# A change to a kernel

A Trainium2 kernel in raw Bass. Each change is traced through the code before it is run; then its result is given, and at the end why.

## The inputs

The reference program's inputs, by name, type and shape:

~~~text
dense_ctx: float32 [1024, 16]
ids: int32 [1024, 32]
tbl_0: float32 [1250, 64]
tbl_1: float32 [12500, 64]
tbl_2: float32 [12500, 64]
tbl_3: float32 [1250, 64]
tbl_4: float32 [125000, 64]
tbl_5: float32 [1250, 64]
tbl_6: float32 [1000, 64]
tbl_7: float32 [12500, 64]
tbl_8: float32 [12500, 64]
tbl_9: float32 [1250, 64]
tbl_10: float32 [12500, 64]
tbl_11: float32 [1250, 64]
tbl_12: float32 [125000, 64]
tbl_13: float32 [125000, 64]
tbl_14: float32 [1000, 64]
tbl_15: float32 [1000, 64]
tbl_16: float32 [12500, 64]
tbl_17: float32 [1000, 64]
tbl_18: float32 [12500, 64]
tbl_19: float32 [1000, 64]
tbl_20: float32 [12500, 64]
tbl_21: float32 [1000, 64]
tbl_22: float32 [1250, 64]
tbl_23: float32 [1000, 64]
tbl_24: float32 [1250, 64]
tbl_25: float32 [1250, 64]
tbl_26: float32 [1000, 64]
tbl_27: float32 [1000, 64]
tbl_28: float32 [1250, 64]
tbl_29: float32 [1000, 64]
tbl_30: float32 [1000, 64]
tbl_31: float32 [1000, 64]
W_top1: float32 [512, 512]
b_top1: float32 [512]
W_top2: float32 [512, 256]
b_top2: float32 [256]
W_top3: float32 [256, 1]
L0_rec_kernel: float32 [64, 496, 64]
~~~

## The kernel

This version passes the check below. Lines that stand in the diff are not repeated here, as marked.

~~~python
import numpy as np
import concourse.bass as bass
from concourse import mybir
from contextlib import ExitStack
BATCH, FIELDS, EMBED, DENSE = 1024, 32, 64, 16
PAIRS = FIELDS * (FIELDS - 1) // 2
HID1, HID2 = 512, 256
P = 128
TILES = FIELDS // 2
# ... lines 10 to 39 stand in the diff
FIELD_AT = list(range(FIELDS))
for here, there in ((4, 14), (5, 15), (7, 17), (8, 19), (9, 21)):
    FIELD_AT[here], FIELD_AT[there] = there, here
FRONT = (2, 3, 4, 0, 1)
PRODUCTS, FIRST_SMALL = 3, 4
BY_PRODUCT = range(PRODUCTS)
SPLIT = ((0, 112), (112, PART))
BY_VECTOR = 5
BY_SCALAR = CHUNKS - BY_VECTOR
def tile_at(m):
    b, tile = divmod(m, TILES)
    return b, FRONT[tile] if b == 0 and tile < len(FRONT) else tile
def rows_needed(b, tile):
# ... lines 53 to 91 stand in the diff
        self.done.append(self.now)
        self.copied = self.now + COPY
# ... lines 94 to 119 stand in the diff
    with ExitStack() as ctx:
        def sb(name, shape, dt=f32):
            return ctx.enter_context(nc.sbuf_tensor(name, shape, dt))
        def pb(name, shape):
# ... lines 124 to 138 stand in the diff
        y_sb = sb("y_sb", [P, BATCH // 4])
        ids_sb = sb("ids_sb", [P, BATCH // P * FIELDS], u32)
        ident = sb("ident", [P, P])
        row_number = sb("row_number", [P, CHUNKS])
        sel = sb("sel", [P, 62])
        w1_sb, w2_sb = rows[:, :, 0:P], rows[:, 0:HID1 * HID2 // P // P, P:2 * P]
        def cols_of(b):
            return slice(b * SIZE, (b + 1) * SIZE)
# ... lines 147 to 153 stand in the diff
        id_numbers = prod_flat[0:PART, (PRING - PRODUCTS) * 2 * SIZE:].rearrange("p (t h n) -> p t h n", t=PRODUCTS, h=2)
        def h1T(g, cols):
            return k_flat[:, g * BATCH + cols.start:g * BATCH + cols.stop]
        def h2T(g, cols):
            return k_flat[:, (4 + g) * BATCH + cols.start:(4 + g) * BATCH + cols.stop]
        u_ps = pb("u_ps", [P, URING, 2, SIZE])
        t_ps = pb("t_ps", [P, SIZE])
        z_ps = pb("z_ps", [P, SIZE])
        id_ps = u_ps[0:PART, URING - 1]
        def h_ps(n):
            return u_ps[:, n % 6 // 2, n % 2, :]
        def place_of(m):
            return z_ps if m in BY_PRODUCT and m % 2 == 0 else t_ps
        ids_in, ident_zero, ident_ready = sem("ids_in"), sem("ident_zero"), sem("ident_ready")
        row_number_ready, ones_by_dve, ones_by_act, distance_ready = sem("row_number_ready"), sem("ones_by_dve"), sem("ones_by_act"), sem("distance_ready")
        small_ids_in, small_table_in = sem("small_ids_in"), [sem(f"small_table_in{t}") for t in range(PRODUCTS)]
        one_line_ready, one_row_ready, ids_copied, id_row_ready, ids_spread = sem("one_line_ready"), sem("one_row_ready"), sem("ids_copied"), sem("id_row_ready"), sem("ids_spread")
        sel_zero, sel_ready = sem("sel_zero"), sem("sel_ready")
        gathered = [sem(f"gathered{s}") for s in range(LANES)]
# ... lines 173 to 182 stand in the diff
            nc.gpsimd.memset(ident[:], 0.0).then_inc(ident_zero, 1)
            pool.wait_ge(ident_zero, 1)
            nc.gpsimd.affine_select(out=ident[:], in_=ident[:], compare_op=ALU.not_equal, fill=1.0, base=0,
                                    pattern=[[-1, P]], channel_multiplier=1).then_inc(ident_ready, 1)
            nc.gpsimd.iota(row_number[:], [[1, CHUNKS]], base=0, channel_multiplier=CHUNKS,
                           allow_small_or_imprecise_dtypes=True).then_inc(row_number_ready, 1)
            pool.wait_ge(ids_in, 16)
            for m in range(LOOKED_UP):
# ... lines 191 to 206 stand in the diff
        @block.sync
        def _(sp):
            sp.dma_start(ids_sb[:], ids).then_inc(ids_in, 16)
            sp.dma_start(small_ids, first_ids).then_inc(small_ids_in, 16)
# ... lines 211 to 218 stand in the diff
                b, d = SELFS[n]
                tile = DOUBLES[d][0]
# ... lines 221 to 250 stand in the diff
        @block.scalar
        def _(act):
            def rows_out(m):
# ... lines 254 to 262 stand in the diff
            def copy_ids(t):
                act.wait_ge(ids_spread, 2 * t + 2)
                nc.scalar.activation(id_numbers[:, t], id_ps, ACT.Copy).then_inc(ids_copied, 1)
            def make_ones(t):
                for c in range(BY_VECTOR, CHUNKS):
                    nc.scalar.activation(ones[t % 2][c], id_numbers[:, t], ACT.Abs, scale=-1.0, bias=row_number[0:PART, c:c + 1]).then_inc(distance_ready, 1)
                for c in range(BY_VECTOR, CHUNKS):
                    act.wait_ge(distance_ready, t * BY_SCALAR + c - BY_VECTOR + 1)
                    nc.scalar.activation(ones[t % 2][c], ones[t % 2][c], ACT.Relu, scale=-1.0, bias=1.0).then_inc(ones_by_act, 1)
            for t in range(2):
                copy_ids(t)
            for t in range(2):
                act.wait_ge(ids_copied, t + 1)
                make_ones(t)
                if t == 0:
                    copy_ids(2)
# ... lines 279 to 294 stand in the diff
                act.wait_ge(h1_ps_ready, n + 1)
                nc.scalar.activation(h1T(m, cols), h_ps(n), ACT.Relu, bias=b1_sb[:, m:m + 1]).then_inc(h1_ready, 1)
            for n in range(8):
                h1_out(n)
            for n in range(4):
                m, cols = n % 2, slice(n // 2 * 512, (n // 2 + 1) * 512)
                act.wait_ge(h2_ps_ready, n + 1)
                nc.scalar.activation(h2T(m, cols), h_ps(8 + n), ACT.Relu, bias=b2_sb[:, m:m + 1]).then_inc(h2_ready, 1)
            act.wait_ge(y_ps_ready, 1)
            nc.scalar.activation(y_sb[0:97, :], h_ps(12)[0:97, 0:(BATCH // 4)], ACT.Copy).then_inc(y_ready, 1)
        @block.vector
# ... lines 306 to 311 stand in the diff
            nc.vector.memset(sel[0:EMBED, 30:31], 1.0).then_inc(sel_ready, 1)
            nc.vector.memset(sel[EMBED:P, 31:32], 1.0).then_inc(sel_ready, 1)
            dve.wait_ge(small_ids_in, 16)
            for t in range(PRODUCTS):
                part = slice(2 * SIZE * t, 2 * SIZE * (t + 1))
                nc.vector.tensor_copy(id_row[:, part], small_ids[:, part]).then_inc(id_row_ready, 1)
            dve.wait_ge(row_number_ready, 1)
            for t in range(PRODUCTS):
                dve.wait_ge(ids_copied, t + 1)
                if t >= 2:
# ... lines 322 to 341 stand in the diff
                if count and n >= URING:
# ... lines 343 to 353 stand in the diff
                if t > 0:
                    pe.wait_ge(ids_copied, t)
                for h in range(2):
                    first = SIZE * (2 * t + h)
                    nc.tensor.matmul(id_ps[:, h], one_row[:], id_row[:, first:first + SIZE], start=True, stop=True).then_inc(ids_spread, 1)
            def look_up(m):
                pe.wait_ge(small_table_in[m], 16 * 2 * len(SPLIT))
                if m >= 2:
                    pe.wait_ge(rows_ready, m - 1)
                for c in range(CHUNKS):
                    if c < BY_VECTOR:
                        pe.wait_ge(ones_by_dve, m * BY_VECTOR + c + 1)
                    else:
                        pe.wait_ge(ones_by_act, m * BY_SCALAR + c - BY_VECTOR + 1)
                    for h in range(2):
# ... lines 369 to 376 stand in the diff
                    pe.wait_ge(prod_ready, n - URING + 1)
                pe.wait_ge(rows_ready, rows_needed(b, tile_of(d)))
                if DOUBLES[d][1] is not None:
# ... lines 380 to 406 stand in the diff
            fill(0, 4)
# ... lines 408 to 415 stand in the diff
                        look_up(m)
# ... lines 417 to 431 stand in the diff
                m, cols = n % 4, slice(n // 4 * 512, (n // 4 + 1) * 512)
                for r in range(ZROWS):
# ... lines 434 to 444 stand in the diff
                h1_product(n)
            pe.wait_ge(w2_in, 16)
            for n in range(4):
                m, cols = n % 2, slice(n // 2 * 512, (n // 2 + 1) * 512)
                pe.wait_ge(h1_ready, max(4 * (n // 2 + 1), n + 3))
                for g in range(HID1 // P):
                    op = nc.tensor.matmul(h_ps(8 + n), w2_sb[:, g * (HID2 // P) + m, :], h1T(g, cols), start=g == 0, stop=g == HID1 // P - 1)
                op.then_inc(h2_ps_ready, 1)
            pe.wait_ge(small_in, 48)
            for g in range(HID2 // P):
                for k in range(4):
                    if k % 2 == 0:
                        pe.wait_ge(h2_ready, k + g + 1)
                    op = nc.tensor.matmul(h_ps(12)[32 * k:32 * k + 1, 0:(BATCH // 4)], w3_sb[:, g:g + 1], h2T(g, slice(k * (BATCH // 4), (k + 1) * (BATCH // 4))),
                                          start=g == 0, stop=g == HID2 // P - 1)
            op.then_inc(y_ps_ready, 1)
def kernel(**inputs):
    import concourse.bacc as bacc
    from concourse.bass_utils import run_bass_kernel_spmd
    nc = bacc.Bacc("TRN2", target_bir_lowering=False, num_devices=1)
    arrays = {}
    def dram(name, a):
        a = np.ascontiguousarray(a)
        arrays[name] = a
        return nc.dram_tensor(name, a.shape, mybir.dt.from_np(a.dtype), kind="ExternalInput").ap()
# ... lines 470 to 478 stand in the diff
                    if double[1] is not None:
                        tile, s = double[side]
                        moves, other = FIELD_AT[2 * tile + bank], FIELD_AT[2 * s + half]
                    else:
# ... lines 483 to 497 stand in the diff
            dram("w3", np.asarray(inputs["W_top3"]).reshape(-1, P).T)]
    out = nc.dram_tensor("out", (1, BATCH), mybir.dt.float32, kind="ExternalOutput").ap()
    tower(nc, *args, out)
    r = run_bass_kernel_spmd(nc, [arrays], core_ids=[0])
    return r.results[0]["out"].reshape(BATCH, 1)
~~~

## The check

Each version is built for the chip and then run in the instruction-level simulator with its race detector on. The run must end, and the outputs must be finite and agree with the reference within bounds. A version can fail by a data race, a semaphore race, a deadlock, NaN or inf, wrong values, a read of memory that it has not written, or a refusal by the build. The simulator fills memory that was never written with NaN and refuses most reads of bytes that still belong to an earlier tile.

## Change 1, to the kernel above

~~~diff
--- before.py
+++ after.py
@@ -10,30 +10,37 @@
 SIZE = 512
 BLOCKS = BATCH // SIZE
 SUBS = SIZE // P
-DOUBLES = []
+K_ORDER = []
 for tile in range(TILES):
-    DOUBLES += [((tile, s), (tile, s + 1)) for s in range(0, tile - 1, 2)]
+    K_ORDER += [((tile, s), (tile, s + 1)) for s in range(0, tile - 1, 2)]
     if tile % 4 == 3:
-        DOUBLES.append(((tile - 2, tile - 3), (tile, tile - 1)))
+        K_ORDER.append(((tile - 2, tile - 3), (tile, tile - 1)))
     if tile % 8 == 7:
-        DOUBLES.append((tile, None))
+        K_ORDER.append((tile, None))
+NK = len(K_ORDER)
+IN_PASSES = [((tile, 0), (tile, 1)) for tile in range(2, TILES)]
+DOUBLES = [double for double in K_ORDER if double not in IN_PASSES]
 ND = len(DOUBLES)
-SLOTS = 16
-ZROWS = -(-ND // SLOTS)
-PIECES = 2 * ND * BLOCKS
-assert ND == 62 and ZROWS == 4 and 8 * (ZROWS * SLOTS - ND) == DENSE
+SLOTS, ZROWS = 16, 4
+NP = len(IN_PASSES) // 2 * SUBS
+SUMS = 16
+assert NK == 62 and ND == (ZROWS - 1) * SLOTS and NP == 28 and len(IN_PASSES) * 8 + DENSE == P
+def k_of(d):
+    return K_ORDER.index(DOUBLES[d])
 def self_tile(tile, bank, half, side):
     return tile - 7 + 4 * side + 2 * bank + half
 def z_row(d, bank, half, side):
     return d // SLOTS, 32 * (2 * side + bank) + 2 * (d % SLOTS) + half
-def dense_row(n):
-    return 32 * (n // 4) + 28 + n % 4
+def pass_row(tile, bank, field):
+    return 8 * (tile - 2) + 4 * bank + field
 def tile_of(d):
     return DOUBLES[d][0] if DOUBLES[d][1] is None else DOUBLES[d][1][0]
-URING, PRING, RING, LANES = 3, 8, 8, 8
+def pass_of(j):
+    return 2 + 2 * (j // SUBS), j % SUBS
+URING, PRING, CRING, RING, LANES = 3, 6, 3, 4, 8
 BURST = 4
 def sums_behind(n):
-    return range(max(0, n // 2 - 3), n // 2 - 1) if n % BURST == BURST - 1 else range(0)
+    return range(max(0, n // 2 - 2), n // 2) if n % BURST == 1 else range(0)
 LOOKED_UP = BLOCKS * TILES
 SMALL, CHUNKS = 1000, 8
 PART = SMALL // CHUNKS
@@ -53,39 +60,52 @@
     return b * TILES + max(tile + 1, len(FRONT) if b == 0 else 0)
 def lane_count(m):
     return 32 * SUBS * (m // LANES + (m % LANES not in BY_PRODUCT))
-AHEAD = 7
-def pieces_in_front(m, part):
-    return max(0, (2 * SUBS * (m - AHEAD) + part) * 2 * ND // (2 * SUBS * TILES))
-K_FIRST = [min(d for d, double in enumerate(DOUBLES) if (double[1] or double)[0] == tile) for tile in range(2, TILES)] + [ND]
+IN_TURN = [m for m in range(LOOKED_UP) if tile_at(m)[1] >= 2 and m not in BY_PRODUCT]
+def tiles_in_front(m):
+    place = IN_TURN.index(m) if m in IN_TURN else 0
+    return max(0, m - LANES + 1, IN_TURN[place - RING] + 1 if place >= RING else 0)
+AHEAD = 46
+def pieces_in_front(m):
+    return max(0, (2 * SUBS * m - AHEAD) * (2 * ND + NP) // (2 * SUBS * TILES))
+PAUSES = {4: 1, 5: 3}
+K_FIRST = [min(d for d, double in enumerate(K_ORDER) if (double[1] or double)[0] == tile) for tile in range(2, TILES)] + [NK]
 K_AFTER_TILE = [max(0, tile - 2) for tile in range(2, TILES)]
 START, GATHER, LANDING = 3.2, 1.25, 2.35
-PIECE, SUM, TURN, TRANSPOSE, COPY, FILL, PRODUCT = 0.87, 0.87, 0.17, 0.66, 0.8, 0.23, 7.0
+PIECE, SUM, TURN, TRANSPOSE, COPY, FOLD, FILL, PRODUCT = 0.87, 0.87, 0.17, 0.66, 0.8, 0.83, 0.23, 7.0
 class Plan:
     def __init__(self):
-        self.before, self.behind, self.sums, self.fill = [], [], [], [0] * LOOKED_UP
-        self.now, self.copied, self.issued, self.there, self.done, self.here, self.through = 5.5, 0, START, [], [], [], [0]
-        while len(self.before) < PIECES:
+        self.order, self.before, self.behind, self.added, self.sums, self.folded = [], [], [], [], [], []
+        self.fill = [0] * LOOKED_UP
+        self.now, self.copied, self.issued, self.there, self.done, self.here = 6.5, 0, START, [], [], []
+        self.open, self.passes, self.summed, self.folds, self.pieces, self.through, self.marks = [], 0, [], 0, 0, [0], [(0, 0, 0)]
+        while self.pieces < BLOCKS * 2 * ND:
             self.step()
+        while self.open:
+            self.add_sums(SUMS, 0)
     def landed(self, m):
         while len(self.there) <= m:
             n = len(self.there)
             if n in BY_PRODUCT:
                 self.there.append(0)
                 continue
-            self.issued = max(self.issued, self.done[n - RING] if n >= RING else 0, self.through[pieces_in_front(n, 0)]) + 2 * SUBS * GATHER
+            self.issued = max(self.issued, self.done[tiles_in_front(n) - 1] if tiles_in_front(n) else 0, self.through[pieces_in_front(n)]) + 2 * SUBS * GATHER
             self.there.append(self.issued - GATHER + LANDING)
         return self.there[m]
     def next_there(self):
         return self.landed(len(self.done))
     def left(self):
-        n = len(self.before)
-        while n < PIECES and rows_needed(n // (2 * ND), tile_of(n // 2 % ND)) <= len(self.done):
+        n = self.pieces
+        while n < BLOCKS * 2 * ND and rows_needed(n // (2 * ND), tile_of(n // 2 % ND)) <= len(self.done):
             n += 1
-        return n - len(self.before)
+        return n - self.pieces
+    def pass_there(self):
+        b, j = divmod(self.passes, NP)
+        return b < BLOCKS and len(self.open) < CRING and rows_needed(b, pass_of(j)[0] + 1) <= len(self.done)
     def transpose(self, into):
         m = len(self.done)
         if self.next_there() > self.now:
-            self.fill[m] = int(0.8 * (self.next_there() - self.now) / FILL)
+            if m < len(FRONT):
+                self.fill[m] = int(0.8 * (self.next_there() - self.now) / FILL)
             self.now = self.next_there()
         into.append(m)
         self.now += PRODUCT if m in BY_PRODUCT else TURN + TRANSPOSE
@@ -94,26 +114,80 @@
     def step(self):
         left, more = self.left(), len(self.done) < LOOKED_UP
         if more and (left == 0 or left == 1 and len(self.done) < TILES):
+            if self.next_there() > self.now and self.pass_there():
+                self.add_pass()
+                return
             self.transpose(self.here)
-            if not self.left():
-                return
+            if left == 0:
+                if self.left() and self.pass_there():
+                    self.add_pass()
+                if len(self.done) < TILES or not self.left():
+                    return
         self.add_piece()
-    def add_piece(self):
-        n = len(self.before)
-        if self.left() and rows_needed(n // (2 * ND), tile_of(n // 2 % ND)) == len(self.done):
-            self.now = max(self.now, self.copied)
+    def append(self, what):
+        self.order.append(what)
         self.before.append(self.here)
         self.here = []
         self.behind.append([])
-        self.sums.append(sums_behind(n))
+        self.added.append(range(0))
+        self.sums.append([])
+        self.folded.append(None)
         self.now += PIECE
         self.through.append(self.now + PIECE)
-        if n % BURST == BURST - 1:
+        self.mark()
+        self.add_sums(6 if len(self.open) == CRING or self.pieces >= BLOCKS * 2 * ND - ND else 4, 2)
+    def mark(self, added=0):
+        self.marks.append((self.now, len(self.order), added or self.marks[-1][2]))
+    def in_front(self, m, part):
+        first, last = (next(mark[0] for mark in self.marks if mark[1] == n * (2 * ND + NP)) for n in (1, BLOCKS))
+        due = first + (last - first) / (2 * SUBS * (LOOKED_UP - TILES)) * (2 * SUBS * (m - TILES) - AHEAD + part)
+        return max(mark for mark in self.marks if mark[0] <= max(0, due))
+    def add_piece(self):
+        n = self.pieces
+        b, p = divmod(n, 2 * ND)
+        if self.left() and rows_needed(b, tile_of(p // 2)) == len(self.done):
+            self.now = max(self.now, self.copied)
+        self.append((b, p, None))
+        self.pieces += 1
+        if n % BURST == 1:
+            if self.pass_there():
+                self.add_pass()
+            if self.pass_there() and len(self.open) < 2:
+                self.add_pass()
             if len(self.done) < LOOKED_UP and self.next_there() <= self.now - 1.5:
                 self.transpose(self.behind[-1])
-            self.now += SUM * len(self.sums[-1]) + 2 * TURN
+            self.added[-1] = sums_behind(n)
+            self.now += TURN
+            for double in self.added[-1]:
+                self.now += SUM
+                self.mark(double + 1)
+            self.now += TURN
+            if self.summed and len(self.order) > self.summed[0] + 3:
+                self.summed.pop(0)
+                self.folded[-1] = self.folds
+                self.folds += 1
+                self.now += FOLD
+    def add_pass(self):
+        b, j = divmod(self.passes, NP)
+        self.append((b, None, j))
+        self.open.append([len(self.order) - 1, b, j, 0])
+        self.passes += 1
+    def add_sums(self, count, distance):
+        while count > 0 and self.open and self.open[0][0] <= len(self.order) - 1 - distance and self.open[0][1] <= self.folds:
+            n, b, j, first = self.open[0]
+            end = min(SUMS, first + count)
+            count -= end - first
+            self.sums[-1].append((b, j, first, end))
+            self.open[0][3] = end
+            if end == SUMS:
+                self.open.pop(0)
+                if j == NP - 1:
+                    self.summed.append(len(self.order))
 PLAN = Plan()
+AT = {what: n for n, what in enumerate(PLAN.order)}
+PIECES = len(PLAN.order)
 SELFS = [(b, d) for b in range(BLOCKS) for d in range(ND) if DOUBLES[d][1] is None]
+assert PIECES == len(AT) == BLOCKS * (2 * ND + NP) and PLAN.folds == BLOCKS
 def tower(nc, ids, first_ids, tables, kern, dense, w1, b1, w2, b2, w3, out):
     f32, f32r, u32 = mybir.dt.float32, mybir.dt.float32r, mybir.dt.uint32
     ALU, ACT = mybir.AluOpType, mybir.ActivationFunctionType
@@ -124,15 +198,19 @@
             return ctx.enter_context(nc.psum_tensor(name, shape, f32))
         def sem(name):
             return ctx.enter_context(nc.semaphore(name))
-        k_sb = sb("k_sb", [P, ND, 2, P])
+        k_sb = sb("k_sb", [P, NK, 2, P])
         rows = sb("rows", [P, TILES, BATCH])
         nat = sb("nat", [P, RING, SUBS, P])
-        with nc.sbuf_tensor("id_row", [1, 2 * SIZE * PRODUCTS], f32r) as id_row, nc.sbuf_tensor("one_row", [1, PART], f32r) as one_row:
+        nat01 = sb("nat01", [P, BLOCKS, SUBS, 2, P])
+        with nc.sbuf_tensor("id_row", [1, 2 * SIZE * PRODUCTS], f32r) as id_row:
             pass
         prod = sb("prod", [P, PRING, 2, SIZE])
+        pass_prod = sb("pass_prod", [P, CRING, 2, 2, 2 * P])
+        z_nat = sb("z_nat", [P, SUBS, P])
         zT = sb("zT", [P, ZROWS, BATCH])
+        with nc.sbuf_tensor("one_row", [1, PART], f32r) as one_row:
+            pass
         by_self = sb("by_self", [P, 2, 2, SIZE])
-        dense_T = sb("dense_T", [P, BATCH])
         w3_sb = sb("w3_sb", [P, HID2 // P])
         b1_sb = sb("b1_sb", [P, HID1 // P])
         b2_sb = sb("b2_sb", [P, HID2 // P])
@@ -147,7 +225,7 @@
         k_flat = k_sb.rearrange("p d s n -> p (d s n)")
         prod_flat = prod.rearrange("p r b n -> p (r b n)")
         small = [zT[0:PART, t, SIZE * h:SIZE * (h + 1)].rearrange("p (c n) -> p c n", c=CHUNKS) for t in range(PRODUCTS) for h in range(2)]
-        last_of_k = k_flat[0:PART, (ND - 32) * 2 * P:].rearrange("p (c h n) -> p c h n", c=CHUNKS, h=2)
+        last_of_k = k_flat[0:PART, (NK - 32) * 2 * P:].rearrange("p (c h n) -> p c h n", c=CHUNKS, h=2)
         ones = [[rows[0:PART, 2 * c:2 * c + 2, SIZE:] for c in range(CHUNKS)], [last_of_k[:, c] for c in range(CHUNKS)]]
         small_ids = k_flat[0:1, 16 * 2 * P:16 * 2 * P + 2 * SIZE * PRODUCTS].bitcast(u32)
         one_line = k_flat[0:1, 28 * 2 * P:28 * 2 * P + PART]
@@ -173,10 +251,15 @@
         transposed, rows_ready, by_self_in = sem("transposed"), sem("rows_ready"), sem("by_self_in")
         k_in = [sem(f"k_in{n}") for n in range(TILES)]
         u_ready, prod_ready, summed, z_out = sem("u_ready"), sem("prod_ready"), sem("summed"), sem("z_out")
-        dense_zero, dense_in = sem("dense_zero"), sem("dense_in")
+        z_zero, pass_summed, z_transposed, zT_out = sem("z_zero"), sem("pass_summed"), sem("z_transposed"), sem("zT_out")
+        dense_in = [sem(f"dense_in{b}") for b in range(BLOCKS)]
         w1_in, w2_in, small_in = sem("w1_in"), sem("w2_in"), sem("small_in")
         h1_ps_ready, h1_ready, h2_ps_ready, h2_ready = sem("h1_ps_ready"), sem("h1_ready"), sem("h2_ps_ready"), sem("h2_ready")
         y_ps_ready, y_ready, stored = sem("y_ps_ready"), sem("y_ready"), sem("stored")
+        def nat_of(m, s):
+            b, tile = tile_at(m)
+            return nat01[:, b, s, tile, :] if tile < 2 else nat[:, IN_TURN.index(m) % RING, s, :]
+        block_done = [max(AT[b, 2 * ND - 1, None], AT[b, None, NP - 1]) + 1 for b in range(BLOCKS)]
         block = ctx.enter_context(nc.Block())
         @block.gpsimd
         def _(pool):
@@ -191,16 +274,21 @@
                 if m in BY_PRODUCT:
                     continue
                 b, tile = tile_at(m)
-                if m >= RING:
-                    pool.wait_ge(transposed, m - RING + 1)
+                if m in PAUSES:
+                    pool.wait_ge(transposed, PAUSES[m])
+                if tiles_in_front(m):
+                    pool.wait_ge(transposed, tiles_in_front(m))
                 for n in range(SUBS):
                     for h in range(2):
-                        if pieces_in_front(m, 2 * n + h):
-                            pool.wait_ge(prod_ready, pieces_in_front(m, 2 * n + h))
+                        _, pieces, added = PLAN.in_front(m, 2 * n + h)
+                        if pieces:
+                            pool.wait_ge(u_ready, pieces)
+                        if added:
+                            pool.wait_ge(summed, added)
                         f = 2 * tile + h
                         col = (b * SUBS + n) * FIELDS + f
                         pool.indirect_dma_start(
-                            nat[:, m % RING, n, h * EMBED:(h + 1) * EMBED], None, tables[f],
+                            nat_of(m, n)[:, h * EMBED:(h + 1) * EMBED], None, tables[f],
                             bass.IndirectOffsetOnAxis(ids_sb[:, col:col + 1], 0)).then_inc(gathered[m % LANES], 16)
             for m in range(LOOKED_UP - LANES, LOOKED_UP):
                 pool.wait_ge(gathered[m % LANES], lane_count(m))
@@ -211,8 +299,8 @@
             def small_load(t):
                 for h in range(2):
                     table = tables[FIRST_SMALL + 2 * t + h].rearrange("(p c) n -> p c n", c=CHUNKS)
-                    for part_first, part_end in SPLIT:
-                        sp.dma_start(small[2 * t + h][part_first:part_end], table[part_first:part_end]).then_inc(small_table_in[t], 16)
+                    for first, end in SPLIT:
+                        sp.dma_start(small[2 * t + h][first:end], table[first:end]).then_inc(small_table_in[t], 16)
             for t in range(PRODUCTS):
                 small_load(t)
             def by_self_load(n):
@@ -221,30 +309,33 @@
                 sp.wait_ge(rows_ready, rows_needed(b, tile))
                 if n > 0:
                     last_b, last_d = SELFS[n - 1]
-                    sp.wait_ge(prod_ready, 2 * (last_b * ND + last_d) + 2)
+                    sp.wait_ge(prod_ready, AT[last_b, 2 * last_d + 1, None] + 1)
                 for bank in range(2):
                     for half in range(2):
                         t = self_tile(tile, bank, half, 0)
                         sp.dma_start(by_self[EMBED * half:EMBED * (half + 1), :, bank, :],
                                      rows[EMBED * (1 - bank):EMBED * (2 - bank), t:t + 5:4, cols_of(b)]).then_inc(by_self_in, 16)
+            def dense_load(b):
+                sp.dma_start(z_nat[:, :, P - DENSE:P], dense[:, b * SUBS:(b + 1) * SUBS, :]).then_inc(dense_in[b], 16)
             for n, (first, end) in enumerate(zip(K_FIRST, K_FIRST[1:])):
                 if K_AFTER_TILE[n] == 9:
                     by_self_load(0)
                 if K_AFTER_TILE[n]:
                     sp.wait_ge(transposed, K_AFTER_TILE[n])
                 sp.dma_start(k_sb[:, first:end], kern[:, first:end]).then_inc(k_in[n + 2], 16)
-            sp.wait_ge(dense_zero, 1)
-            for k in range(4):
-                sp.dma_start(dense_T[dense_row(4 * k):dense_row(4 * k) + 4, :], dense[4 * k:4 * k + 4]).then_inc(dense_in, 16)
             sp.dma_start(w3_sb[:], w3).then_inc(small_in, 16)
             sp.dma_start(b1_sb[:], b1).then_inc(small_in, 16)
             sp.dma_start(b2_sb[:], b2).then_inc(small_in, 16)
+            sp.wait_ge(z_zero, 1)
+            dense_load(0)
             by_self_load(1)
-            sp.wait_ge(prod_ready, 2 * ND)
+            sp.wait_ge(z_transposed, 1)
+            dense_load(1)
+            sp.wait_ge(prod_ready, block_done[0])
             sp.dma_start(w1_sb, w1).then_inc(w1_in, 16)
             sp.dma_start(w2_sb, w2).then_inc(w2_in, 16)
-            for n in range(2, len(SELFS)):
-                by_self_load(n)
+            by_self_load(2)
+            by_self_load(3)
             sp.wait_ge(y_ready, 1)
             sp.dma_start(out.rearrange("o (k n) -> (o k) n", k=4), y_sb[0:P:32, :]).then_inc(stored, 16)
             sp.wait_ge(stored, 16)
@@ -254,9 +345,25 @@
                 b, tile = tile_at(m)
                 act.wait_ge(transposed, m + 1)
                 nc.scalar.activation(rows[:, tile, cols_of(b)], place_of(m)[:], ACT.Copy).then_inc(rows_ready, 1)
+            def add_along(b, j, first, end):
+                tile, s = pass_of(j)
+                if first == 0:
+                    act.wait_ge(prod_ready, AT[b, None, j] + 1)
+                    if b > 0:
+                        act.wait_ge(z_transposed, b)
+                for x in range(first, end):
+                    bank, t, field = x // 8, x // 4 % 2, x % 4
+                    row = pass_row(tile + t, bank, field)
+                    of = pass_prod[:, (b * NP + j) % CRING, bank, t, field * EMBED:(field + 1) * EMBED]
+                    op = nc.scalar.activation(of, of, ACT.Copy, accum_out=z_nat[:, s, row:row + 1])
+                if end == SUMS:
+                    op.then_inc(pass_summed, 1)
             def z_evacuate(b, g):
-                act.wait_ge(summed, b * ND + min(ND, (g + 1) * SLOTS))
+                act.wait_ge(summed, b * ND + (g + 1) * SLOTS)
                 nc.scalar.activation(zT[:, g, cols_of(b)], z_ps[:], ACT.Copy).then_inc(z_out, 1)
+            def zT_evacuate(b):
+                act.wait_ge(z_transposed, b + 1)
+                nc.scalar.activation(zT[:, ZROWS - 1, cols_of(b)], t_ps[:], ACT.Copy).then_inc(zT_out, 1)
             act.wait_ge(ident_ready, 1)
             nc.scalar.activation(y_sb[:, 0:1], ident[:, 0:1], ACT.Copy)
             act.wait_ge(row_number_ready, 1)
@@ -279,16 +386,21 @@
             rows_out(0)
             act.wait_ge(ids_copied, 3)
             make_ones(2)
+            act.wait_ge(z_zero, 1)
             for n in range(PIECES):
                 for m in PLAN.before[n]:
                     if m > 0:
                         rows_out(m)
+                for which in PLAN.sums[n]:
+                    add_along(*which)
                 for m in PLAN.behind[n]:
                     rows_out(m)
-                for d in PLAN.sums[n]:
-                    if d % ND % SLOTS == SLOTS - 1 or d % ND == ND - 1:
+                for d in PLAN.added[n]:
+                    if d % ND % SLOTS == SLOTS - 1:
                         z_evacuate(d // ND, d % ND // SLOTS)
-            z_evacuate(BLOCKS - 1, ZROWS - 1)
+                if PLAN.folded[n] is not None:
+                    zT_evacuate(PLAN.folded[n])
+            z_evacuate(BLOCKS - 1, ZROWS - 2)
             act.wait_ge(small_in, 48)
             def h1_out(n):
                 m, cols = n % 4, slice(n // 4 * 512, (n // 4 + 1) * 512)
@@ -306,6 +418,7 @@
         def _(dve):
             nc.vector.memset(one_line, 1.0).then_inc(one_line_ready, 1)
             nc.vector.memset(sel[:], 0.0).then_inc(sel_zero, 1)
+            nc.vector.memset(z_nat[:], 0.0).then_inc(z_zero, 1)
             dve.wait_ge(one_line_ready, 1)
             nc.vector.tensor_copy(one_row[:], one_line).then_inc(one_row_ready, 1)
             dve.wait_ge(sel_zero, 1)
@@ -322,20 +435,31 @@
                     dve.wait_ge(transposed, t - 1)
                 for c in range(BY_VECTOR):
                     nc.vector.tensor_scalar(ones[t % 2][c], id_numbers[:, t], row_number[0:PART, c:c + 1], None, ALU.is_equal).then_inc(ones_by_dve, 1)
-            nc.vector.memset(dense_T[:], 0.0).then_inc(dense_zero, 1)
-            for n in range(PIECES):
-                b, p = divmod(n, 2 * ND)
+            def multiply_piece(n, b, p):
                 d, side = divmod(p, 2)
-                u, to = u_ps[:, n % URING], prod[:, n % PRING]
+                u, a = u_ps[:, n % URING], b * 2 * ND + p
+                to = prod[:, a % PRING]
                 dve.wait_ge(u_ready, n + 1)
-                if n >= PRING:
-                    dve.wait_ge(summed, (n - PRING) // 2 + 1)
+                if a >= PRING:
+                    dve.wait_ge(summed, (a - PRING) // 2 + 1)
                 if DOUBLES[d][1] is not None:
                     by = rows[:, DOUBLES[d][side][1], cols_of(b)]
                     nc.vector.tensor_tensor(to, u, by.unsqueeze(1).to_broadcast([P, 2, SIZE]), ALU.mult).then_inc(prod_ready, 1)
                 else:
                     dve.wait_ge(by_self_in, 64 * (SELFS.index((b, d)) + 1))
                     nc.vector.tensor_tensor(to, u, by_self[:, side], ALU.mult).then_inc(prod_ready, 1)
+            def multiply_pass(n, b, j):
+                u, k = u_ps[:, n % URING].rearrange("p h (t x) -> p h t x", t=2), b * NP + j
+                dve.wait_ge(u_ready, n + 1)
+                if k >= CRING:
+                    dve.wait_ge(pass_summed, k - CRING + 1)
+                by = nat01[:, b, pass_of(j)[1]].rearrange("p t n -> p (t n)").unsqueeze(1).unsqueeze(1)
+                nc.vector.tensor_tensor(pass_prod[:, k % CRING], u, by.to_broadcast([P, 2, 2, 2 * P]), ALU.mult).then_inc(prod_ready, 1)
+            for n, (b, p, j) in enumerate(PLAN.order):
+                if p is not None:
+                    multiply_piece(n, b, p)
+                else:
+                    multiply_pass(n, b, j)
         @block.tensor
         def _(pe):
             def fill(n, count):
@@ -343,11 +467,13 @@
                     pe.wait_ge(prod_ready, n - URING + 1)
                 for _ in range(count):
                     nc.tensor.matmul(u_ps[:, n % URING, 0, 0:P], ident[:], ident[:], start=True, stop=True)
-            def transpose(m):
+            def transpose(m, folds):
                 pe.wait_ge(gathered[m % LANES], lane_count(m))
                 pe.wait_ge(rows_ready, m if m - 1 not in BY_PRODUCT else m - 1)
+                if folds:
+                    pe.wait_ge(zT_out, folds)
                 for s in range(SUBS):
-                    op = nc.tensor.transpose(t_ps[:, s * P:(s + 1) * P], nat[:, m % RING, s, :], ident[:])
+                    op = nc.tensor.transpose(t_ps[:, s * P:(s + 1) * P], nat_of(m, s), ident[:])
                 op.then_inc(transposed, 1)
             def spread_ids(t):
                 pe.wait_ge(id_row_ready, t + 1)
@@ -369,8 +495,16 @@
                         op = nc.tensor.matmul(place_of(m)[EMBED * h:EMBED * (h + 1), :], small[2 * m + h][:, c], ones[m % 2][c][:, h],
                                               start=c == 0, stop=c == CHUNKS - 1)
                 op.then_inc(transposed, 1)
-            def interact(n):
-                b, p = divmod(n, 2 * ND)
+            def fold(b, tiles):
+                pe.wait_ge(pass_summed, (b + 1) * NP)
+                pe.wait_ge(dense_in[b], 16)
+                pe.wait_ge(rows_ready, tiles)
+                if b > 0:
+                    pe.wait_ge(zT_out, b)
+                for s in range(SUBS):
+                    op = nc.tensor.transpose(t_ps[:, s * P:(s + 1) * P], z_nat[:, s, :], ident[:])
+                op.then_inc(z_transposed, 1)
+            def interact(n, b, p):
                 d, side = divmod(p, 2)
                 u = u_ps[:, n % URING]
                 if n >= URING:
@@ -380,27 +514,37 @@
                     tile = DOUBLES[d][side][0]
                     for h in range(2):
                         part = slice(EMBED * h, EMBED * (h + 1))
-                        op = nc.tensor.matmul(u[:, h, :], k_sb[part, d, side, :], rows[part, tile, cols_of(b)], start=True, stop=True)
+                        op = nc.tensor.matmul(u[:, h, :], k_sb[part, k_of(d), side, :], rows[part, tile, cols_of(b)], start=True, stop=True)
                 else:
                     for turn in range(2):
                         for h in range(2):
                             half = turn ^ h
                             tile = self_tile(DOUBLES[d][0], h, half, side)
                             part, into = slice(EMBED * h, EMBED * (h + 1)), slice(EMBED * half, EMBED * (half + 1))
-                            op = nc.tensor.matmul(u[into, h, :], k_sb[part, d, side, into], rows[part, tile, cols_of(b)], start=True, stop=True)
+                            op = nc.tensor.matmul(u[into, h, :], k_sb[part, k_of(d), side, into], rows[part, tile, cols_of(b)], start=True, stop=True)
+                op.then_inc(u_ready, 1)
+            def interact_pass(n, b, j):
+                first, s = pass_of(j)
+                at = b * SIZE + s * P
+                if n >= URING:
+                    pe.wait_ge(prod_ready, n - URING + 1)
+                pe.wait_ge(rows_ready, rows_needed(b, first + 1))
+                for t in range(2):
+                    k = K_ORDER.index(((first + t, 0), (first + t, 1)))
+                    for h in range(2):
+                        part = slice(EMBED * h, EMBED * (h + 1))
+                        op = nc.tensor.matmul(u_ps[:, n % URING, h, t * 2 * P:(t + 1) * 2 * P], rows[part, first + t, at:at + P],
+                                              k_sb[part, k].rearrange("p s n -> p (s n)"), start=True, stop=True)
                 op.then_inc(u_ready, 1)
             def add_up(double):
                 b, d = divmod(double, ND)
                 g, slot = divmod(d, SLOTS)
                 if slot == 0 and double > 0:
-                    pe.wait_ge(z_out, b * ZROWS + g)
-                if slot == 0 and g == ZROWS - 1:
-                    pe.wait_ge(dense_in, 64)
-                    nc.tensor.matmul(z_ps[:], ident[:], dense_T[:, cols_of(b)], start=True, stop=False)
-                pe.wait_ge(prod_ready, 2 * double + 2)
+                    pe.wait_ge(z_out, b * (ZROWS - 1) + g)
+                pe.wait_ge(prod_ready, AT[b, 2 * d + 1, None] + 1)
                 for k in range(4):
                     op = nc.tensor.matmul(z_ps[32 * k:32 * k + 32, :], sel[:, 30 - 2 * slot:62 - 2 * slot], prod[:, (2 * double + k // 2) % PRING, k % 2],
-                                          start=slot == 0 and g < ZROWS - 1, stop=slot == SLOTS - 1 or d == ND - 1)
+                                          start=slot == 0, stop=slot == SLOTS - 1)
                 op.then_inc(summed, 1)
             pe.wait_ge(ident_ready, 1)
             pe.wait_ge(one_row_ready, 1)
@@ -408,8 +552,8 @@
             for t in range(2):
                 spread_ids(t)
             pe.wait_ge(sel_ready, 2)
-            k_here = 1
-            for n in range(PIECES):
+            k_here, tiles, folds = 1, 0, 0
+            for n, (b, p, j) in enumerate(PLAN.order):
                 for m in PLAN.before[n]:
                     fill(n, PLAN.fill[m])
                     if m in BY_PRODUCT:
@@ -417,15 +561,24 @@
                         if m == 0:
                             spread_ids(2)
                     else:
-                        transpose(m)
-                while k_here < tile_of(n // 2 % ND):
+                        transpose(m, folds)
+                    tiles += 1
+                needed = tile_of(p // 2) if p is not None else pass_of(j)[0] + 1
+                while k_here < needed:
                     k_here += 1
                     pe.wait_ge(k_in[k_here], 16)
-                interact(n)
+                if p is not None:
+                    interact(n, b, p)
+                else:
+                    interact_pass(n, b, j)
                 for m in PLAN.behind[n]:
-                    transpose(m)
-                for double in PLAN.sums[n]:
+                    transpose(m, folds)
+                    tiles += 1
+                for double in PLAN.added[n]:
                     add_up(double)
+                if PLAN.folded[n] is not None:
+                    fold(PLAN.folded[n], tiles)
+                    folds += 1
             for double in range(BLOCKS * ND - BURST // 2, BLOCKS * ND):
                 add_up(double)
             def h1_product(n):
@@ -434,11 +587,13 @@
                     op = nc.tensor.matmul(h_ps(n), w1_sb[:, r * (HID1 // P) + m, :], zT[:, r, cols], start=r == 0, stop=r == ZROWS - 1)
                 op.then_inc(h1_ps_ready, 1)
             pe.wait_ge(w1_in, 16)
-            pe.wait_ge(z_out, (BLOCKS - 1) * ZROWS)
+            pe.wait_ge(z_out, (BLOCKS - 1) * (ZROWS - 1))
+            pe.wait_ge(zT_out, BLOCKS - 1)
             pe.wait_ge(prod_ready, PIECES)
             for n in range(4):
                 h1_product(n)
-            pe.wait_ge(z_out, BLOCKS * ZROWS)
+            pe.wait_ge(z_out, BLOCKS * (ZROWS - 1))
+            pe.wait_ge(zT_out, BLOCKS)
             for n in range(4, 8):
                 if n >= 6:
                     pe.wait_ge(h1_ready, n - 5)
@@ -470,9 +625,9 @@
     k_in = np.asarray(inputs["L0_rec_kernel"])
     w1_in = np.asarray(inputs["W_top1"])
     first = [r * (2 * FIELDS - r - 1) // 2 - r - 1 for r in range(FIELDS)]
-    k_rows = np.zeros((2, EMBED, ND, 2, 2, EMBED), k_in.dtype)
+    k_rows = np.zeros((2, EMBED, NK, 2, 2, EMBED), k_in.dtype)
     w1_rows = np.zeros((ZROWS, P, HID1), w1_in.dtype)
-    for d, double in enumerate(DOUBLES):
+    for k, double in enumerate(K_ORDER):
         for side in range(2):
             for bank in range(2):
                 for half in range(2):
@@ -483,15 +638,17 @@
                         t = self_tile(double[0], bank, half, side)
                         moves, other = FIELD_AT[2 * t + bank], FIELD_AT[2 * t + 1 - bank]
                     pair = first[min(moves, other)] + max(moves, other)
-                    k_rows[bank, :, d, side, half] = k_in[:, pair] if moves > other else k_in[:, pair].T
-                    w1_rows[z_row(d, bank, half, side)] = w1_in[pair]
-    for n in range(DENSE):
-        w1_rows[ZROWS - 1, dense_row(n)] = w1_in[PAIRS + n]
+                    k_rows[bank, :, k, side, half] = k_in[:, pair] if moves > other else k_in[:, pair].T
+                    if double in DOUBLES:
+                        w1_rows[z_row(DOUBLES.index(double), bank, half, side)] = w1_in[pair]
+                    else:
+                        w1_rows[ZROWS - 1, pass_row(tile, bank, 2 * s + half)] = w1_in[pair]
+    w1_rows[ZROWS - 1, P - DENSE:P] = w1_in[PAIRS:]
     ids = np.asarray(inputs["ids"])[:, FIELD_AT]
     first_ids = ids[0:SIZE, FIRST_SMALL:FIRST_SMALL + 2 * PRODUCTS].T.reshape(1, -1).view(np.uint32)
     ids = ids.reshape(BATCH // P, P, FIELDS).transpose(1, 0, 2).reshape(P, -1).view(np.uint32)
     args = [dram("ids", ids), dram("first_ids", first_ids), [dram(f"tbl_{f}", np.asarray(inputs[f"tbl_{f}"])) for f in FIELD_AT],
-            dram("kern", k_rows.reshape(P, ND, 2, P)), dram("dense", np.asarray(inputs["dense_ctx"]).T),
+            dram("kern", k_rows.reshape(P, NK, 2, P)), dram("dense", np.asarray(inputs["dense_ctx"]).reshape(BATCH // P, P, DENSE).transpose(1, 0, 2)),
             dram("w1", w1_rows.transpose(1, 0, 2).reshape(P, -1, P)), dram("b1", np.asarray(inputs["b_top1"]).reshape(-1, P).T),
             dram("w2", np.asarray(inputs["W_top2"]).reshape(-1, P, HID2).transpose(1, 0, 2).reshape(P, -1, P)),
             dram("b2", np.asarray(inputs["b_top2"]).reshape(-1, P).T),
~~~

### Trace

1. The diff, in order.
- Plan constants: `DOUBLES` shrinks from 62 to 48. 14 tile pairs become `IN_PASSES`, and `PRING` 8→6, `CRING` 3, nat `RING` 8→4.
- `Plan`: mixed order of pieces and passes; lists `added`, `sums`, `folded`, `marks`.
- Buffers: `nat01`, `pass_prod` and `z_nat` are new, `dense_T` is gone, and `one_row` moves under `by_self`.
- Semaphores: `z_zero`, `pass_summed`, `z_transposed`, `zT_out`, `dense_in[b]`.
- Pool: gathers into `nat_of`, with waits on `transposed`, `u_ready`, `summed`.
- SP: dense loads into `z_nat`; changed by_self, w1 and w2 waits.
- ACT: `add_along`, `zT_evacuate`. DVE: `multiply_pass`. PE: `interact_pass`, `fold`.
- Host: layouts of dense and w1.

2. Counts. `K_ORDER` has 62 entries. Tiles 2..15 give 14 passes' doubles, so ND = 48 = 3*16, NP = 14//2*4 = 28, and 14*8+16 = 128. These module asserts hold. Pieces plus passes per block are 96+28 = 124.

3. Space per partition in bytes: k_sb 63488, rows 65536, nat 8192, nat01 8192, prod 24576, pass_prod 12288, z_nat 2048, zT 16384, by_self 8192, w3/b1/b2 32, y_sb 1024, ids_sb 1024, ident 512, row_number 32, sel 248. The sum is 211768. The Trainium skill's SBUF page gives about 208 KiB usable. It fits by about 1 KiB, with only small room for padding.

4. Do the aliases still hold? `id_row` takes 3072*4 = 12288 bytes, exactly prod slots 0..2, and `id_numbers` starts at (6-3)*1024 elements, slot 3. They abut. `one_row` would have fallen on `id_numbers`, hence its move to `by_self`. The last read of `one_row` is `spread_ids(2)` after look_up(0). `by_self_load(0)` waits `rows_ready` 8, which PE and ACT reach later. The first prod write follows `rows_needed` ≥ 5, after look_up(2), which consumed all ones. Closed.

5. Gather slots. IN_TURN is 5..15, 18..31. For m=9, place is 4 and `tiles_in_front` is max(2, 6) = 6, so tile 5 has been transposed before its slot is rewritten. m=11: max(4, 8) = 8. m=16 and 17 go to `nat01[:, 1]`, never reused. Lane m%8 is reused only after `transposed` ≥ m-7, so two tiles never share a lane in flight. m=31: place 24, IN_TURN[20]+1 = 28. DVE reads `nat01` after `u_ready`, behind PE's `gathered` waits for m=3,4 (tiles 0,1), as all block 0 work needs five rows.

6. Product rings. Piece a=6 waits `summed` 1, and double 0 is added at n=5, since `sums_behind(5)` = range(0,2). n=9 gives 2,3; n=97 gives 46,47; n=189 gives 92,93; the tail loop takes 94,95. `z_evacuate` for block 0, g=2 sits at n=97; the final one is after the loop. `z_out` waits b*3+g match. For passes, k=3 waits `pass_summed` 1; the plan admits a pass only with fewer than three open, so the closing sums stand earlier in ACT's stream.

7. PSUM. `interact_pass` at index n waits `prod_ready` n-2, freeing slot n%3. Matmuls for h=0 and h=1 write separate banks, and t=0,1 write columns 0:256 and 256:512. Does the second start=True spoil the first? The Trainium skill's PSUM page says bits are cleared, not data, and neither region accumulates, so the data stand. `fold` writes `t_ps` after `rows_ready` ≥ tiles, and the next transpose waits `zT_out` folds. ACT reads it after `z_transposed`.

8. Operand layout. Pass output is [batch, (side, half, 64)] = rows.T @ k, the same k orientation as a piece. `nat01` columns are field 2*side+half. `add_along` x maps to bank x//8, t, field; x=13 is bank 1, t 1, field 1, row 8*(tile-1)+5. The host writes `pass_row(tile, bank, 2*s+half)` for it. Rows 0..111 are all filled, and dense fills 112..127 from a matching (p, b*4+s) layout. The DVE operands have three free dimensions and one PSUM input, which is legal.

9. ACT accumulation. `accum_out` goes to a [P,1] column; the 16 outputs are disjoint and each copy is in place element for element. Among the 16 copies of one pass, no ACT instruction reads or overwrites an earlier one's output, so no wait is missing between them. The increment stands on the last copy of a strict FIFO queue. Could block 1 add to block 0's column, since `z_nat` is cleared once? The Trainium skill's activation-tables page describes a sum along the free dimension into the engine's accumulator; it does not say the destination is added to. Overwriting makes both blocks right; this is a residual doubt.

10. `z_nat` reuse. The memset precedes the dense DMA through `z_zero`, and ACT waits it too. `fold(b)` waits `pass_summed` (b+1)*28 and `dense_in[b]`. Block 1 sums wait `z_transposed` 1 at first==0, and the plan holds them until folds ≥ 1. `dense_load(1)` waits the same.

11. SP order. It waits `z_transposed` 1 before `by_self_load(2)`, which DVE needs at block 1's self double d=8, pieces 16,17. Is fold 0 late enough to deadlock? Sums run at four or six per order position (448 against 496 available), and the last passes need only tile 15, with 16 pieces of block 0 left after it. The fold therefore falls near the block boundary by the planner's rates. w1 loads over rows block 0 after `block_done[0]`, covering PE, DVE and the by_self DMAs.

12. Pool throttles. `in_front` asks for marks at a planned time. m=31, part 7 is (120-46+7)/128 = 63% through block 1, while the plan's landing begins from order 202*124//128 = 195, 57%, plus ten microseconds of gather. Were a mark past tile m's own transpose, Pool and PE would lock. The estimates are near one another, but landing adds the gather time and 1.1 µs; piece 80 of 96 is the first that needs tile 31. This does not show a cycle, yet the margin is not provable by hand. PAUSES 4:1 and 5:3 need only table products 0..2.

13. Tail. PE waits `zT_out` 1 then 2, `z_out` 3 then 6, and `prod_ready` PIECES before reusing u_ps. All are reached.

14. Weighing. No certain fault was found. The likeliest miss is a planner-made deadlock (step 12), then block 1 sums if the column were added to. The riskiest new access is ACT writing `z_nat` for block 1, closed by `act.wait_ge(z_transposed, b)`. The forecast is a pass.

Verdict before the run: it passes the check (chance of passing: 72 in 100).

### Result

The version deadlocked.

~~~text
DeadlockException: Deadlock detected!
simulate(): machine quiescent with 18 timeline(s) still parked — deadlock:
  Core 0: PL waits for PE, PE waits for PL.
  Core 0: PL is stuck at I-168 (RegisterMove, just before kernel.py:290): u_ready (Sem145) is 9 and must be >= 10. PE I-3355 (Matmult, kernel.py:517) would add 1, but comes 7 instructions after I-3347, where PE is stuck; 238 more instructions would add to it.
  Core 0: PE is stuck at I-3347 (EventSemaphore, just before kernel.py:476): gathered6 (Sem124) is 112 and must be >= 128. PL I-169 (DMACopy, kernel.py:290) would add 16, but comes 1 instruction after I-168, where PL is stuck; 24 more instructions would add to it.
  Cor
~~~

## Trying a fix

Step 12 raised this kind of cycle but tested only m=31. The message, cut after its third entry, has PE at `gathered6` 112 of 128: seven of tile 6's eight gathers have landed. Pool holds the eighth, part 7, until `u_ready` is 10, but PE has issued nine pieces and must transpose tile 6 before it issues the tenth. The wait comes from `PLAN.in_front`. For m=6, part=7 its `due` is `first` minus 119/128 of block 1's duration, so block 1's rate is carried back over block 0, whose arrivals set its pace. Nothing ties `due` to the tile's own transpose. A repair must keep both counts, `u_ready` and `summed`, before that transpose for every tile. The planned issue time of the same gather, from `self.there[m]`, is such a bound, and one place serves both waits.

~~~diff
--- before.py
+++ after.py
@@ -142,4 +142,5 @@
         first, last = (next(mark[0] for mark in self.marks if mark[1] == n * (2 * ND + NP)) for n in (1, BLOCKS))
         due = first + (last - first) / (2 * SUBS * (LOOKED_UP - TILES)) * (2 * SUBS * (m - TILES) - AHEAD + part)
+        due = min(due, self.there[m] - LANDING - (2 * SUBS - 1 - part) * GATHER)
         return max(mark for mark in self.marks if mark[0] <= max(0, due))
     def add_piece(self):
~~~

`transpose` in the plan never starts before `there[m]`, and mark times never fall. A mark at least `LANDING` earlier therefore stands before tile m's transpose in PE's order, for pieces and sums alike, so this cycle cannot recur for any tile. Slot safety still rests on `tiles_in_front`, and no memory is added. What remains is what the early stop hid: the late `by_self_load(2)` behind `z_transposed`, and the accumulated columns of `z_nat`. A pass is likelier than not. Chance of passing: 73 in 100.

The patched version passed the check.

The pass confirms that this cycle is gone and that no second fault shows in the check; the patched version was not run on a chip. The patch cures the fault: the `min` places the demand for pieces and for sums in front of each gathered tile's transpose. It adds no order and gives up only throttling, wherever the tile's planned issue comes before the old `due`. Where the try says that PE has issued "nine pieces", these are five pieces and four passes, since both add to `u_ready`.

## Why change 1 failed

The rule comes from the code: a Pool wait inside tile m's gathers must not need a piece, a pass or a sum that PE issues only after `transpose(m)`.

The former kernel used one `pieces_in_front(m, part)` in both the plan and Pool, and for tile 6 it asks nothing. The change split them: the plan gates tile 6's landing by `pieces_in_front(6)` = 2·124//128 = 1 order, while Pool takes its demand from `in_front`.

A chip would hang too (not run): the waits are static and no timing meets them, an unsatisfiable set of waits in the sense of the Trainium skill's debugging-hangs page.

The trace in hindsight. Step 12 went wrong. It named the right mechanism, "Were a mark past tile m's own transpose, Pool and PE would lock", then tried only m=31 and closed on "The estimates are near one another". It took the last tile to stand for all. The two block 1 percentages, 63% and 57%, are right, but the formula is anchored to block 1 and extrapolated backwards, so the early block 0 tiles are where it can drift.

The order list up to tile 6's transpose is short enough to count: pieces 0 to 4 and passes 0 to 3, nine orders. Stepping `Plan`'s clock for `first`, `last` and the tenth mark would have shown the demand of 10. So step 12's "the margin is not provable by hand" is false as well: `Plan` has no input from the run, and for this tile the margin can be worked out.

The space total, gather slots, rings and row maps recount correctly. Step 9's doubt over accumulation is not answered by the deadlock. The patched version keeps those lines and passes, so the simulator does not add to the column; that settles nothing about the chip.

To carry over. When a throttle wait is computed from a planned clock, compare its demand, per tile and per part, with the number of orders, and for `summed` the number of sums, placed before that tile's own transpose, starting with the first tiles where the demand is nonzero.
